# A change to a kernel

A Trainium2 kernel in raw Bass. Each change is traced through the code before it is run; then its result is given, and at the end why.

## The inputs

From the reference program:

~~~python
kernel_name = 'mk_prb_d1_jaxref_r2_8697a6'
~~~

The reference program's inputs, by name, type and shape:

~~~text
L0_attn_x: float32 [4, 1024, 1024]
L0_attn_Wq: float32 [1024, 1024]
L0_attn_bq: float32 [1024]
L0_attn_Wk: float32 [1024, 1024]
L0_attn_bk: float32 [1024]
L0_attn_Wv: float32 [1024, 1024]
L0_attn_bv: float32 [1024]
L0_attn_Wg: float32 [1024, 1024]
L0_attn_bg: float32 [1024]
L0_attn_Wo: float32 [1024, 1024]
L0_attn_bo: float32 [1024]
L0_attn_gn_w: float32 [1024]
L0_attn_gn_b: float32 [1024]
L0_attn_decay: float32 [16]
L0_ffn_weight: float32 [1024, 1024]
L0_ffn_bias: float32 [1024]
L0_ffn_x_tensor_scale: float32 []
~~~

## The kernel

This version passes the check below. Parts that the changes do not touch are left out, as marked.

~~~python
from contextlib import ExitStack
import numpy as np
import concourse.bass as bass
from concourse import mybir
F32 = mybir.dt.float32
F16 = mybir.dt.float16
BF16 = mybir.dt.bfloat16
I32 = mybir.dt.int32
ALU = mybir.AluOpType
ACT = mybir.ActivationFunctionType
AX_X = mybir.AxisListType.X
ds = bass.ds
P = 128
BATCH, SEQ, E = 4, 1024, 1024
HEADS = 16
HD = E // HEADS
PAIRS = HEADS // 2
KT = E // P
HK = KT // 2
GROUP = 512
CH = GROUP // P
GROUPS = BATCH * SEQ // GROUP
VW = HD + 1
SUB = 64
SUBS = GROUP // SUB
BLK = 16
NB = GROUP // BLK
# ... lines 28 to 33 left out
SLICES = 2 * len(MATS)
BATCHES = PAIRS // 2 + 1
# ... lines 36 to 40 left out
START, FIRST, SECOND, THIRD, MIDDLE, TAIL = range(6)
QUANTIZE = (SECOND, THIRD)
BODIES = (0, CH, CH, CH, CH * (GROUPS - 3), CH)
# ... lines 44 to 51 stand in the diff
    "gated": (1, 2, 2, 2, 2, 0), "y_ready": (1, 2, 2, 2, 2, 0),
    "xn_ready": (4, 1, 1, 1, 1, 0), "xq_ready": (1, 1, 1, 1, 1, 0),
    "xhi_ready": (8, 1, 1, 1, 1, 0), "xlo_ready": (1, 1, 1, 1, 1, 0), "xT_full": (8, 0, 0, 0, 0, 0), "xnT_ready": (8, 0, 0, 0, 0, 0),
# ... lines 55 to 67 stand in the diff
PRIMED_POOL = ("gated", "y_ready", "xlo_ready")
PRIMED_SP = ("out_stored", "xq_moved", "xqf_moved", "x_moved")
PRIMED = PRIMED_PE + PRIMED_ACT + PRIMED_DVE + PRIMED_POOL + PRIMED_SP
def at(name, phase, body, k):
    unit = 16 if name in DMA else 1
    if phase == START:
        return ((name in PRIMED) + k) * unit
    base = PER[name][START] + sum(PER[name][f] * BODIES[f] for f in range(FIRST, phase))
# ... lines 76 to 94 stand in the diff
    elif phase == TAIL:
        for i in range(CH):
            body(TAIL, i, 0, i, GROUPS)
    else:
        group = {SECOND: 1, THIRD: 2}[phase]
        with eng.Fori(0, BODIES[phase]) as i:
            body(phase, i, group % 2, i, group)
def build(nc, a):
    with ExitStack() as ctx:
        def sb(name, shape, dt=F32):
            return ctx.enter_context(nc.sbuf_tensor(name, shape, dt))
        def bank(name):
            return ctx.enter_context(nc.psum_tensor(name, [P, GROUP], F32))
        xnT = sb("xnT", [P, 2, 2, KT, GROUP], F16)
        yT = sb("yT", [P, 2, 2, PAIRS, GROUP], F16)
        wo = sb("wo", [P, 2, KT, E], F16)
        wf = sb("wf", [P, KT, E], BF16)
# ... lines 112 to 119 stand in the diff
        lam = sb("lam", [P, PAIRS])
        out_bias = sb("out_bias", [P, E])
        cols = sb("cols", [P, 7])
        maxs = sb("maxs", [P, 53])
        alls = sb("alls", [P, 53])
        found = sb("found", [P, BATCHES, 2, 7])
        back = sb("back", [P, BATCHES, 2, 7])
# ... lines 127 to 131 left out
        kT = sb("kT", [P, GROUP])
        kparts = sb("kparts", [P, 2, GROUP], F16)
        qparts = sb("qparts", [P, 2, GROUP], F16)
        v_bias = sb("v_bias", [P, E])
        qT = sb("qT", [P, 2, GROUP])
        gate = sb("gate", [P, 2, GROUP])
        kn = sb("kn", [P, CH, 2, HD])
        v1 = sb("v1", [P, CH, 4, VW])
        probs = sb("probs", [P, 2, CH, P])
        state = sb("state", [P, SUBS, VW])
        gn = sb("gn", [P, GROUP])
        work = sb("work", [P, GROUP])
# ... lines 144 to 147 left out
        xm = sb("xm", [P, GROUP])
        xq = sb("xq", [P, E], BF16)
        xhl = sb("xhl", [P, 2, E], F16)
        ftile = sb("ftile", [P, E])
# ... lines 152 to 158 stand in the diff
        x_r6, w_ts, w_r6, ffn_scale, out_scale, y_gain, y_least = (col(i) for i in range(7))
        const = {name: consts[:, first:first + n] for name, (first, n) in CONSTS.items()}
        ident, ages, causal, pos, dec_h, dec_c, left, x_ts = (const[name] for name in (
            "ident", "ages", "causal", "pos", "dec_h", "dec_c", "left", "ts"))
        bias = const["bias"].rearrange("p (n r) -> p n r", n=4)
        gnp = const["gnp"].rearrange("p (n r) -> p n r", n=2)
# ... lines 165 to 168 left out
        four = ctx.enter_context(nc.psum_tensor("four", [P, 4, GROUP], F32))
        sc = [four[:, 0], four[:, 1]]
        ao = [four[:, 2], four[:, 3]]
        s = {name: ctx.enter_context(nc.semaphore(name)) for name in PER}
        const_in = ctx.enter_context(nc.semaphore("const_in"))
        bias_in = ctx.enter_context(nc.semaphore("bias_in"))
        raw_in = [ctx.enter_context(nc.semaphore(f"raw_in{c}")) for c in range(SLICES)]
        stored = [ctx.enter_context(nc.semaphore(f"stored{c}")) for c in range(SLICES)]
        bounded = ctx.enter_context(nc.semaphore("bounded"))
        summed = ctx.enter_context(nc.semaphore("summed"))
        sums_read = ctx.enter_context(nc.semaphore("sums_read"))
        ones_set = ctx.enter_context(nc.semaphore("ones_set"))
        row_max = ctx.enter_context(nc.semaphore("row_max"))
        row_turned = ctx.enter_context(nc.semaphore("row_turned"))
        f_in = [ctx.enter_context(nc.semaphore(f"f_in{j}")) for j in range(2)]
        f_spread = ctx.enter_context(nc.semaphore("f_spread"))
        f_turned = ctx.enter_context(nc.semaphore("f_turned"))
        scales = ctx.enter_context(nc.semaphore("scales"))
        s["scale_step"] = ctx.enter_context(nc.semaphore("scale_step"))
        hi_done = ctx.enter_context(nc.semaphore("hi_done"))
        lo_done = ctx.enter_context(nc.semaphore("lo_done"))
        masked = ctx.enter_context(nc.semaphore("masked"))
        ages_scaled = ctx.enter_context(nc.semaphore("ages_scaled"))
        tables = ctx.enter_context(nc.semaphore("tables"))
        x_in = [ctx.enter_context(nc.semaphore(f"x_in{j}")) for j in range(CH)]
        xq1_kept = ctx.enter_context(nc.semaphore("xq1_kept"))
        xq1_back = ctx.enter_context(nc.semaphore("xq1_back"))
        late_in = [ctx.enter_context(nc.semaphore(f"late_in{j}")) for j in range(2)]
        late_out = [ctx.enter_context(nc.semaphore(f"late_out{j}")) for j in range(2)]
        bias_sum = ctx.enter_context(nc.semaphore("bias_sum"))
# ... lines 199 to 204 stand in the diff
        raw = wf[:].rearrange("p a b -> p (a b)").bitcast(F32), yT[:, 1].rearrange("p a b c -> p (a b c)").bitcast(F32)
        raw = [raw[c // 4][:, c % 4 * E:(c % 4 + 1) * E] for c in range(SLICES)]
        def halves(b, c):
            if b == 0 and c < 4:
                return wring[:, c].rearrange("p b k x -> p b (k x)")
            return wo[:, :, c, :]
# ... lines 211 to 216 stand in the diff
        slice_sums = ao[0][:, GROUP - SLICES:GROUP]
        xs = [xt[:], probs[:].rearrange("p a b c -> p (a b c)"), ftile[:], qT[:].rearrange("p a b -> p (a b)")]
        x_banks = [four[:, 2], four[:, 3], four[:, 0], four[:, 1], tp[0], tp[1], mm[0], mm[1]]
        late_x = [xqT[:, 0], xnT[:, 1, 0].rearrange("p k t -> p (k t)").bitcast(BF16).rearrange(
            "p (c k t) -> p c k t", c=CH, k=KT)]
        late_bufs = [xt, ftile]
        late_banks = [sc, ao]
        late_res = probs[:].rearrange("p a b c -> p (a b c)")
        def increment(bk, k):
# ... lines 226 to 228 left out
            first = CH * SUB + c % 2 * VW
            return sc[c // 2][:, first:first + VW]
        block = ctx.enter_context(nc.Block())
        def waiter(eng, phase, body):
            return lambda name, k: eng.wait_ge(s[name], at(name, phase, body, k))
        @block.sync
        def _(sp):
            for name in PRIMED_SP:
                sp.sem_inc(s[name], 16)
# ... lines 238 to 252 left out
                sp.dma_start(xs[t], a["x"][t * P:(t + 1) * P, :]).then_inc(x_in[t], 16)
            for c in range(SLICES):
# ... lines 255 to 261 stand in the diff
                def load_x(ahead):
                    first = group * GROUP + GROUP + q * P + ahead * P
                    sp.dma_start(xt[:], a["x"][ds(first, P), :]).then_inc(s["x_loaded"], 16)
                def load_f():
                    sp.dma_start(ftile[:], a["w_f"][f_rows, :]).then_inc(s["f_loaded"], 16)
                def load_f_raw(t):
                    if t > 1:
                        sp.wait_ge(s["f_max"], at("f_max", START, 0, t - 1))
# ... lines 270 to 272 left out
                def move_x_parts():
                    w("xlo_ready", 1)
                    for j in range(2):
                        sp.dma_start(xnT[:, 1 - parity, j, :, ds(q * P, P)], xhl[:, j, :], transpose=True)\
                          .then_inc(s["x_moved"], 16)
# ... lines 278 to 283 stand in the diff
                      .then_inc(s["xqf_moved"], 16)
                def load_slice(u, n):
                    w(f"mm{n % 2}_full", mm_use(u, n))
# ... lines 287 to 299 left out
                def load_residual(body):
                    sp.wait_ge(s["res_biased"], at("res_biased", TAIL, body, 0))
                    sp.dma_start(late_res, a["x"][ds((GROUPS - 1) * GROUP + body * P, P), :])\
                      .then_inc(s["res_loaded"], 16)
                def load_late(j, body):
                    sp.wait_ge(late_out[j], 16 * body)
                    sp.dma_start(late_bufs[j][:], a["out"][ds(j * GROUP + body * P, P), :]).then_inc(late_in[j], 16)
                def store_late(j):
                    w("late_ready", j + 1)
                    sp.dma_start(a["out"][ds(j * GROUP + i * P, P), :], late_bufs[j][:]).then_inc(late_out[j], 16)
# ... lines 310 to 320 left out
                if phase == TAIL:
# ... lines 322 to 330 left out
                    sp.dma_start(a["out"][rows, :], res[:]).then_inc(s["out_stored"], 16)
                    return
                if phase == FIRST:
# ... lines 334 to 373 left out
                    load_fs(F_TILES[i][1])
                    if i == 1:
# ... lines 376 to 381 stand in the diff
                w("out_stored", 0)
                sp.dma_start(res[:], a["x"][rows, :]).then_inc(s["res_loaded"], 16)
# ... lines 384 to 416 stand in the diff
                load_raw(1, c)
                store_parts(0, c)
            for phase in (FIRST, SECOND, THIRD, MIDDLE, TAIL):
                if phase == SECOND:
                    sp.wait_ge(s["xq_moved"], at("xq_moved", SECOND, 0, 0))
# ... lines 422 to 434 stand in the diff
                sp.wait_ge(late_out[j], 16 * CH)
        @block.gpsimd
        def _(pool):
            for name in PRIMED_POOL:
                pool.sem_inc(s[name], 1)
# ... lines 440 to 445 left out
            pool.wait_ge(tables, 1)
            nc.gpsimd.tensor_tensor(dmask[:], dmask[:], causal.unsqueeze(1).broadcast_to([P, HEADS, SUB]),
# ... lines 448 to 454 stand in the diff
                    nc.gpsimd.tensor_tensor(parts[:, 1], full, parts[:, 0], ALU.subtract)\
                      .then_inc(s["kq_split"], 1)
                def decay_q(u):
                    w("kq_split", 2 * u + 2)
                    factor = qfac[:, ds(q * 2 + u, 1), :].broadcast_to([P, CH, P])
                    nc.gpsimd.tensor_tensor(qT[:, u].rearrange("p (c t) -> p c t", c=CH),
# ... lines 461 to 474 stand in the diff
                def add_biases():
                    w("res_loaded", 1)
                    if phase == TAIL:
                        w("out_stored", 0)
                    nc.gpsimd.tensor_tensor(res[:], late_res if phase == TAIL else res[:], out_bias[:],
                                            ALU.add).then_inc(s["res_biased"], 1)
                def bias_v(j):
                    w("mm1_free", j + 1)
                    pool.sem_inc(pool_turn, 1)
                    out = v1[:, 2 * j:2 * j + 2, :, 0:HD]
                    rows = v_bias[:, ds(q * (2 * P), 2 * P)].rearrange("p (h d) -> p h d", d=HD)
                    nc.gpsimd.tensor_tensor(out, out, rows.unsqueeze(1).broadcast_to([P, 2, 4, HD]), ALU.add)\
                      .then_inc(s["v_ready"], 1)
# ... lines 488 to 514 stand in the diff
                act.sem_inc(s[name], 1)
            act.wait_ge(const_in, 16)
            nc.scalar.activation(kfac[:], dec_h, ACT.Exp, scale=left)
# ... lines 518 to 521 left out
            def copy_x_hi(t, j):
                w("xT_full", 2 * t + j + 1)
                nc.scalar.activation(xnT[:, 0, 0, j * HK:(j + 1) * HK, t * P:(t + 1) * P],
                                     x_banks[2 * t + j][:].rearrange("p (k t) -> p k t", k=HK),
                                     ACT.Copy).then_inc(s["xhi_ready"], 1)
            def square(b, slices):
                for c in slices:
# ... lines 529 to 534 left out
                    nc.scalar.activation(halves(b, c)[:, 0].bitcast(BF16), raw[c], ACT.Square,
                                         accum_out=maxs[:, at_slice:at_slice + 1]).then_inc(bounded, 1)
            def scale_of(b, c):
                return o_up[:, c:c + 1] if b == BATCHES - 1 else up[:, b, c // 4, c % 4:c % 4 + 1]
            def split_hi(b, slices):
                act.wait_ge(scales, b + 2 if b else slices[0] // 4 + 1)
                for c in slices:
                    nc.scalar.activation(halves(b, c)[:, 0], raw[c], ACT.Copy, scale=scale_of(b, c)).then_inc(hi_done, 1)
# ... lines 543 to 550 left out
            def body(phase, i, parity, q, group):
                w = waiter(act, phase, i)
                uses = bank_uses(phase)
                def pair(u):
                    return ds(q * 2 + u, 1)
                def evacuate(u, n):
                    use = g_use(phase, u) if n == 3 else mm_use(u, n)
# ... lines 558 to 563 left out
                    if n % 2 == 0:
                        nc.scalar.activation((kparts, None, qparts)[n][:, 0], mm[0][:], ACT.Identity,
                                             bias=bias[:, n, pair(u)], scale=down[:, n, pair(u)])
                    nc.scalar.activation(dst, mm[n % 2][:], ACT.Silu if n == 3 else ACT.Identity,
                                         bias=bias[:, n, pair(u)], scale=down[:, n, pair(u)])\
                      .then_inc(s[f"mm{n % 2}_free"], 1)
                def x_hi():
                    w("x_moved", 0)
                    w("xn_ready", 1)
                    nc.scalar.activation(xhl[:, 0], xt[:], ACT.Copy).then_inc(s["xhi_ready"], 1)
                def decay_k(u):
                    bk, use = uses[f"k{u}"]
                    w(f"t{bk}_full", use)
                    for h in range(2):
                        last = nc.scalar.activation(
                            kn[:, :, h, :], tp[bk][:].rearrange("p (c h d) -> p c h d", c=CH, h=2)[:, :, h, :],
                            ACT.Copy, scale=kfac[:, ds(q * 4 + 2 * u + h, 1)])
                    last.then_inc(s[f"t{bk}_free"], 1)
                def evacuate_v(j):
                    w("within", 0)
                    w("mm1_full", j + 1)
                    act.sem_inc(act_turn, 1)
# ... lines 586 to 590 left out
                def copy_v(u):
                    bk, use = uses[f"v{u}"]
# ... lines 593 to 598 stand in the diff
                        for h in range(2):
                            g = h * CH + c
                            last = nc.scalar.activation(
                                work[:, c * P + h * HD:c * P + (h + 1) * HD], ao[h][:, c * VW:c * VW + HD],
                                ACT.Identity, bias=gs[:, 1, g:g + 1], scale=gs[:, 4, g:g + 1])
# ... lines 604 to 636 stand in the diff
                evacuate(0, 1)
                if i:
                    affine(1, 1)
# ... lines 640 to 666 left out
        def _(dve):
            for name in PRIMED_DVE:
                dve.sem_inc(s[name], 1)
            here = {"phase": START, "body": 0, "n": 0, "scale_n": 0}
            def then(ins):
# ... lines 672 to 675 left out
                else:
                    ins.then_inc(s["step"], 1)
                    dve.wait_ge(s["step"], at("step", here["phase"], here["body"], here["n"]))
# ... lines 679 to 726 left out
            def x_lo(t, j):
                w("xhi_ready", 2 * t + j + 1)
                parts = (xnT[:, 0, i, j * HK:(j + 1) * HK, t * P:(t + 1) * P] for i in range(2))
                hi, lo = parts
                V.tensor_tensor(lo, x_banks[2 * t + j][:].rearrange("p (k t) -> p k t", k=HK), hi, ALU.subtract)\
                 .then_inc(s["xnT_ready"], 1)
# ... lines 733 to 750 left out
            def slice_scales(b, us, number):
                z, low, high = (f[:, b, us, :] for f in (found, back, up))
                count = us.stop - us.start
# ... lines 754 to 763 left out
                V.tensor_tensor(kq(bias), kq(bias), kq_high, ALU.mult).then_inc(scales, 1)
# ... lines 765 to 789 left out
            def split_lo(b, slices):
                for c in slices:
                    dve.wait_ge(hi_done, SLICES * b + c + 1)
                    scale = o_up[:, c:c + 1] if b == BATCHES - 1 else up[:, b, c // 4, c % 4:c % 4 + 1]
# ... lines 794 to 800 left out
            for j, src in enumerate((gnp[:, 0, :], gnp[:, 1, :], bias[:, 3, :], bias[:, 0, :], bias[:, 2, :])):
                last = V.tensor_reduce(maxs[:, EXTRA + j:EXTRA + j + 1], src, AX_X, ALU.max,
                                       apply_absolute_value=True)
# ... lines 804 to 810 stand in the diff
            then(V.reciprocal(x_r6, x_r6))
            for t in range(CH):
# ... lines 813 to 842 left out
            dve.wait_ge(bias_sum, 1)
            assert here["n"] == PER["step"][START], ("start", here["n"])
# ... lines 845 to 851 stand in the diff
                then(V.tensor_reduce(w_ts, f_max_turned, AX_X, ALU.max))
                then(V.tensor_scalar(w_ts, w_ts, 1.0 / (F8_MAX * F4_MAX), None, ALU.mult))
                then(V.tensor_scalar(w_r6, w_ts, F4_MAX, None, ALU.mult))
                then(V.tensor_tensor(ffn_scale, w_ts, x_ts, ALU.mult))
                then(V.reciprocal(w_r6, w_r6))
            def body(phase, i, parity, q, group):
                w = waiter(dve, phase, i)
                enter(phase, i)
                uses = bank_uses(phase)
                if phase == TAIL:
                    for j in range(2):
                        dve.wait_ge(late_in[j], 16 * (i + 1))
# ... lines 864 to 887 left out
                def states(u):
                    bk, use = uses[f"u{u}"]
# ... lines 890 to 899 left out
                    V.scalar_tensor_tensor(pair, state[:, SUBS - 1], decay, increment(bk, SUBS - 1),
                                           ALU.mult, ALU.add).then_inc(s[f"t{bk}_free"], 1)
# ... lines 902 to 988 left out
                else:
                    f_half(1)
                    emit_half(w, 1, "mm1", 5)
# ... lines 992 to 999 stand in the diff
                        then(V.tensor_copy(ls[:, 17:18], ls[:, 15:16]))
                assert here["n"] == PER["step"][phase], (phase, here["n"])
            def emit_half(w, h, bank, use, after=None):
                o = half(res, h)
                if after:
                    w(f"{after}_free", use)
                if h == 0:
                    w("res_biased", 1)
                w(f"{bank}_full", use)
                V.scalar_tensor_tensor(o, banks[bank][:], out_scale, o, ALU.mult, ALU.add)\
                 .then_inc(s[f"{bank}_free"], 1)
            def emit_linear(w, h, bank, use, after=None, after_use=None):
                o = half(res, h)
                if after:
                    w(f"{after}_free", after_use)
                w(f"{bank}_full", use)
                V.scalar_tensor_tensor(o, banks[bank][:], ffn_scale, o, ALU.mult, ALU.add)\
                 .then_inc(s[f"{bank}_free"], 1)
# ... lines 1018 to 1024 left out
        def _(pe):
            for name in PRIMED_PE:
                pe.sem_inc(s[name], 1)
            MM = nc.tensor.matmul
# ... lines 1029 to 1035 stand in the diff
            pe.wait_ge(row_max, 1)
            for j in range(NEXTRA):
                last = nc.tensor.transpose(turned[:, j * P:(j + 1) * P], spread[:, j * P:(j + 1) * P], ident)
            last.then_inc(row_turned, 1)
            for t in range(CH):
                w("xn_ready", t + 1)
                if t == 2:
                    pe.wait_ge(ones_set, 1)
# ... lines 1044 to 1050 left out
            def finish_half(w, parity, q, h, bank, use):
                w(f"{bank}_free", use - 1)
                out = banks[bank]
                y = yT[:, 1 - parity]
                n = 0
                for k in range(KT):
                    for yj, wj in ((0, 0), (0, 1), (1, 0)):
                        last = MM(out[:], y[:, yj, k, ds(q * P, P)],
                                  wo[:, wj, k, h * GROUP:(h + 1) * GROUP], start=(n == 0), stop=(n == 3 * KT - 1))
                        n += 1
                last.then_inc(s[f"{bank}_full"], 1)
# ... lines 1062 to 1067 left out
            def finish_linear(w, parity, q, h, bank, use):
                w(f"{bank}_free", use - 1)
                pe.wait_ge(s["xqf_moved"], at("xqf_moved", MIDDLE, 0, 0))
                linear(banks[bank][:], xqT[:, 1 - parity], q, h).then_inc(s[f"{bank}_full"], 1)
            def body(phase, i, parity, q, group):
                w = waiter(pe, phase, i)
                uses = bank_uses(phase)
# ... lines 1075 to 1081 stand in the diff
                def add_late(j):
                    if i:
                        w("late_ready", j - 1)
                    for h in range(2):
                        linear(late_banks[j][h], late_x[j], q, h).then_inc(s["late_full"], 1)
                if phase == TAIL:
                    pe.wait_ge(s["xq_moved"], i * 16 + at("xq_moved", TAIL, 0, 1 - CH))
                    add_late(0)
                    if i:
                        add_late(1)
# ... lines 1092 to 1098 stand in the diff
                    finish_half(w, parity, q, 0, "mm0", 1)
                    finish_half(w, parity, q, 1, "t0", 1)
                    return
                def project(u, n):
                    use = g_use(phase, u) if n == 3 else mm_use(u, n)
# ... lines 1104 to 1117 left out
                    last.then_inc(s[f"mm{n % 2}_full"], 1)
                def project_v(j):
# ... lines 1120 to 1132 left out
                    last.then_inc(s["mm1_full"], 1)
                def transpose_kv(u, which, src, evacuated):
                    bk, use = uses[f"{which}{u}"]
                    w(f"mm{evacuated}_free", mm_use(u, evacuated))
                    w(f"t{bk}_free", use - 1)
                    for c in range(CH):
                        last = nc.tensor.transpose(tp[bk][:, c * P:(c + 1) * P], src[:, c * P:(c + 1) * P], ident)
                    last.then_inc(s[f"t{bk}_full"], 1)
                def scores(u):
                    w("kq_split", 2 * u + 2)
                    w("probs_ready", u)
                    pe.sem_inc(pe_turn, 1)
                    for c in range(CH):
                        for kj, qj in ((0, 0), (0, 1), (1, 0)):
                            for par in range(2):
                                for h in range(2):
                                    r, out = slice(h * HD, (h + 1) * HD), slice(par * SUB, (par + 1) * SUB)
                                    at_t = slice(c * P + par * SUB, c * P + (par + 1) * SUB)
                                    last = MM(sc[h][out, c * SUB:(c + 1) * SUB], kparts[r, kj, at_t],
                                              qparts[r, qj, at_t], start=(kj + qj == 0), stop=(kj == 1))
                    last.then_inc(s["scores_full"], 1)
                def v_head(u, h):
# ... lines 1155 to 1164 stand in the diff
                    pe.sem_inc(pe_turn, 1)
                    for k in range(SUBS):
                        rows, c = slice(k % 2 * SUB, (k % 2 + 1) * SUB), k // 2
# ... lines 1168 to 1170 left out
                    last.then_inc(s[f"t{bk}_full"], 1)
                tokens = lambda k: slice(k % 2 * SUB, (k % 2 + 1) * SUB)
                columns = lambda k: slice(k // 2 * VW, (k // 2 + 1) * VW)
                def attend_within(u):
                    w("normed", u)
                    pe.sem_inc(pe_turn, 1)
# ... lines 1177 to 1181 left out
                def attend_earlier(u):
# ... lines 1183 to 1186 left out
                    pe.sem_inc(pe_turn, 1)
# ... lines 1188 to 1192 left out
                    last.then_inc(s["attn_full"], 1)
                pe.wait_ge(s["xnT_ready"], 2 * CH)
                pe.wait_ge(s["x_moved"], group * (CH * 2 * 16) + 16)
# ... lines 1196 to 1198 left out
                    sum_slices(0, 4, 4)
                if phase == FIRST:
# ... lines 1201 to 1212 stand in the diff
                    project_v(1)
                project(1, 0)
                scores(0)
                if phase == FIRST and i:
# ... lines 1217 to 1223 stand in the diff
                else:
                    project(0, 3)
                if phase == FIRST and i == 0:
                    pe.wait_ge(sums_read, 2)
                    sum_slices(1, 0, SLICES)
                state_increments(0)
# ... lines 1230 to 1236 stand in the diff
                    transpose_kv(1, "v", vT, 1)
                project(1, 3)
# ... lines 1239 to 1244 left out
                    return
                pe.wait_ge(s["y_ready"], group * (2 * CH) + 1)
# ... lines 1247 to 1258 stand in the diff
                if phase == MIDDLE:
                    finish_linear(w, parity, q, 1, "mm1", 6)
            run_phase(pe, FIRST, body)
# ... lines 1262 to 1264 left out
def kernel(**inputs):
# ... lines 1266 to 1306 left out
    a["parts"] = nc.dram_tensor("parts", (4, PAIRS + 2, P, 2 * KT * P), F16, kind="Internal").ap()
    a["xq1"] = nc.dram_tensor("xq1", (P, CH * KT * P), BF16, kind="Internal").ap()
# ... lines 1309 to 1312 left out
~~~

## The check

Each version is built for the chip and then run in the instruction-level simulator with its race detector on. The run must end, and the outputs must be finite and agree with the reference within bounds. A version can fail by a data race, a semaphore race, a deadlock, NaN or inf, wrong values, a read of memory that it has not written, or a refusal by the build. The simulator fills memory that was never written with NaN and refuses most reads of bytes that still belong to an earlier tile.

## Change 1, to the kernel above

~~~diff
--- before.py
+++ after.py
@@ -44,8 +44,10 @@
 PER = {
     "mm0_full": (1, 4, 5, 5, 5, 1), "mm0_free": (1, 4, 5, 5, 5, 1),
     "mm1_full": (1, 4, 5, 5, 6, 1), "mm1_free": (1, 4, 5, 5, 6, 1),
-    "t0_full": (0, 5, 4, 4, 4, 1), "t0_free": (1, 5, 4, 4, 4, 1),
-    "t1_full": (0, 3, 2, 2, 3, 1), "t1_free": (1, 3, 2, 2, 3, 1),
+    "t0_full": (-1, 5, 2, 2, 2, 1), "t0_free": (0, 5, 2, 2, 2, 1),
+    "t1_full": (0, 3, 0, 0, 1, 1), "t1_free": (1, 3, 0, 0, 1, 1),
+    "k_joined": (0, 0, 2, 2, 2, 0), "kn_ready": (0, 0, 2, 2, 2, 0),
+    "nhi_ready": (1, 0, 2, 2, 2, 0), "n_split": (1, 0, 2, 2, 2, 0), "n_joined": (1, 0, 2, 2, 2, 0), "gn_ready": (1, 0, 2, 2, 2, 0),
     "scores_full": (0, 2, 2, 2, 2, 0), "probs_ready": (1, 2, 2, 2, 2, 0),
     "v_ready": (0, 0, 2, 2, 2, 0), "kq_split": (0, 4, 4, 4, 4, 0), "qdec_ready": (0, 2, 2, 2, 2, 0),
     "attn_full": (1, 2, 2, 2, 2, 0), "gstats": (0, 2, 2, 2, 2, 0), "within": (0, 2, 2, 2, 2, 0), "normed": (1, 2, 2, 2, 2, 0),
@@ -55,13 +57,14 @@
     "f_max": (1, 2, 0, 0, 0, 0),
     "res_biased": (0, 0, 1, 1, 1, 1), "out_ready": (0, 0, 1, 1, 1, 1), "late_full": (0, 0, 0, 0, 0, 4), "late_added": (0, 0, 0, 0, 0, 4), "late_ready": (0, 0, 0, 0, 0, 2),
     "xqf_ready": (0, 0, 1, 1, 0, 0), "xqf_moved": (1, 0, 1, 1, 0, 0), "f_loaded": (0, 0, 1, 1, 0, 0),
+    "k_moved": (0, 0, 2, 2, 2, 0), "n_moved": (2, 0, 4, 4, 4, 0),
     "xq_moved": (1, 1, 1, 1, 1, 0), "x_moved": (1, 2, 2, 2, 2, 0),
     "x_loaded": (1, 1, 1, 1, 1, 0), "res_loaded": (0, 0, 1, 1, 1, 1),
     "out_stored": (1, 0, 1, 1, 1, 1),
     "w_k": (0, 2, 2, 2, 2, 0), "w_v": (0, 2, 2, 2, 2, 0), "w_q": (0, 2, 2, 2, 2, 0), "w_g": (0, 2, 2, 2, 2, 0),
     "step": (23, 82, 106, 104, 84, 0),
 }
-DMA = {"xq_moved", "xqf_moved", "f_loaded", "x_moved", "x_loaded", "res_loaded", "out_stored", "w_k", "w_v", "w_q", "w_g"}
+DMA = {"k_moved", "n_moved", "xq_moved", "xqf_moved", "f_loaded", "x_moved", "x_loaded", "res_loaded", "out_stored", "w_k", "w_v", "w_q", "w_g"}
 PRIMED_PE = ("mm0_full", "mm1_full", "attn_full")
 PRIMED_ACT = ("mm0_free", "mm1_free", "t0_free", "t1_free", "normed")
 PRIMED_DVE = ("probs_ready", "xq_ready", "f_max")
@@ -76,19 +79,24 @@
     return body * (PER[name][phase] * unit) + (base + k) * unit
 def bank_uses(phase):
     if phase == FIRST:
-        t0, t1 = ("k0", "u0", "v1", "u1", "g1"), ("v0", "k1", "g0")
+        t0, t1 = ("g1", "k0", "u0", "v1", "u1"), ("v0", "k1", "g0")
     else:
-        t0, t1 = ("k0", "u0", "u1", "g1"), ("k1", "g0")
+        t0, t1 = ("u0", "u1"), ()
     return {n: (0, i + 1) for i, n in enumerate(t0)} | {n: (1, i + 1) for i, n in enumerate(t1)}
 def g_use(phase, u):
     return mm_use(u, 3) if phase == FIRST else 3 + u
 def mm_use(u, n):
     return 2 * u + 1 + n // 2
-def run_phase(eng, phase, body):
+def n_use(phase, u):
+    return 0 if phase == FIRST else u + 1
+def run_phase(eng, phase, body, last_body=None):
     if phase == MIDDLE:
         for g in range(GROUPS - 3):
-            with eng.Fori(0, CH) as q:
+            alone = last_body and g == GROUPS - 4
+            with eng.Fori(0, CH - 1 if alone else CH) as q:
                 body(MIDDLE, q + g * CH, (g + 3) % 2, q, g + 3)
+            if alone:
+                last_body(MIDDLE, CH - 1 + g * CH, (g + 3) % 2, CH - 1, g + 3)
     elif phase == FIRST:
         for i in range(CH):
             body(FIRST, i, 0, i, 0)
@@ -112,8 +120,7 @@
         wring = sb("wring", [P, 4, 2, KT, P], F16)
         xqT = sb("xqT", [P, 2, CH, KT, P], BF16)
         consts = sb("consts", [P, NCONST])
-        ones = sb("ones", [P, P])
-        f_row = sb("f_row", [P, P])
+        nparts = sb("nparts", [P, 2, GROUP], F16)
         dmask = sb("dmask", [P, HEADS, SUB])
         qfac = sb("qfac", [P, PAIRS, P])
         kfac = sb("kfac", [P, HEADS])
@@ -152,7 +159,7 @@
         xqf = sb("xqf", [P, E], BF16)
         res = sb("res", [P, E])
         ls = sb("ls", [P, 20])
-        qs = sb("qs", [P, 5, 2 * NB])
+        qs = probs[:].rearrange("p a b c -> p (a b) c")[:, 0:5, SUB:SUB + 2 * NB]
         EXTRA, FMAX = SLICES * BATCHES, SLICES * BATCHES + 5
         col = lambda i: cols[:, i:i + 1]
         extra_max = lambda i: alls[:, EXTRA + i:EXTRA + i + 1]
@@ -199,6 +206,7 @@
         pe_turn = ctx.enter_context(nc.semaphore("pe_turn"))
         v_bias_in = ctx.enter_context(nc.semaphore("v_bias_in"))
         act_turn = ctx.enter_context(nc.semaphore("act_turn"))
+        sp_turn = ctx.enter_context(nc.semaphore("sp_turn"))
         pool_turn = ctx.enter_context(nc.semaphore("pool_turn"))
         wrap_stored = ctx.enter_context(nc.semaphore("wrap_stored"))
         v_ones = ctx.enter_context(nc.semaphore("v_ones"))
@@ -211,6 +219,9 @@
         NEXTRA = FMAX - EXTRA
         f_bufs = [ftile, res]
         vT = xqf[:].bitcast(F32)
+        once = nparts[:].rearrange("p a b -> p (a b)").bitcast(F32)
+        ones, f_row = once[:, 0:P], once[:, P:2 * P]
+        k_turned = kT[:].bitcast(F16).rearrange("p (a t) -> p a t", a=2)
         spread = gate[:].rearrange("p a b -> p (a b)")[:, 0:NEXTRA * P]
         turned = four[:, 0:2].rearrange("p b x -> p (b x)")[:, 0:NEXTRA * P]
         f_max_turned = ao[0][:, CH * VW:CH * VW + P]
@@ -255,7 +266,13 @@
                 load_raw(0, c)
             for dst, name in ((out_bias[:], "bo"), (res[:], "bf")):
                 sp.dma_start(dst, a[name]).then_inc(bias_in, 16)
-            def body(phase, i, parity, q, group):
+            def reload_late():
+                sp.wait_ge(s["mm1_full"], at("mm1_full", MIDDLE, BODIES[MIDDLE] - 1, g_use(MIDDLE, 1)))
+                sp.dma_start(late_x[1].rearrange("p c k t -> p (c k t)"), a["xq1"]).then_inc(xq1_back, 16)
+                sp.wait_ge(s["x_loaded"], at("x_loaded", TAIL, 0, 0))
+                for j in range(2):
+                    sp.dma_start(late_bufs[j][:], a["out"][j * GROUP:j * GROUP + P, :]).then_inc(late_in[j], 16)
+            def body(phase, i, parity, q, group, last=False):
                 w = waiter(sp, phase, i)
                 rows = ds(group * GROUP - GROUP + q * P, P) if phase != FIRST else None
                 f_rows = ds(q * (2 * P) + (phase - SECOND) * P, P) if phase in QUANTIZE else None
@@ -278,6 +295,16 @@
                 def move_x():
                     sp.dma_start(xqT[:, 1 - parity, ds(q, 1)].rearrange("p a k t -> p (a k) t"), xq[:],
                                  transpose=True).then_inc(s["xq_moved"], 16)
+                def move_k(u):
+                    w("kq_split", 2 * u + 1)
+                    sp.sem_inc(sp_turn, 1)
+                    sp.dma_start(k_turned.rearrange("p a (c x) -> p (a c) x", x=P),
+                                 kparts[:].rearrange("p a t -> p (a t)"), transpose=True).then_inc(s["k_moved"], 16)
+                def move_n(u):
+                    w("n_split", n_use(phase, u))
+                    for j in range(2):
+                        sp.dma_start(yT[:, parity, j, ds(q * 2 + u, 1), :].rearrange("p a (c t) -> p (a c) t", t=P),
+                                     nparts[:, j], transpose=True).then_inc(s["n_moved"], 16)
                 def move_f():
                     w("xqf_ready", 1)
                     sp.dma_start(wf[:, :, f_rows], xqf[:], transpose=True)\
@@ -376,6 +403,8 @@
                         sp.wait_ge(stored[5], 16)
                         sp.dma_start(a["parts"][1, PAIRS + 1], a["parts"][1, 1]).then_inc(wrap_stored, 16)
                         sp.dma_start(v_bias[:], a["bv"]).then_inc(v_bias_in, 16)
+                    if i == CH - 1:
+                        move_n(1)
                     return
                 if phase in QUANTIZE:
                     sp.wait_ge(s["f_max"], at("f_max", SECOND, 0, 0))
@@ -384,33 +413,43 @@
                 if phase in QUANTIZE:
                     load_f()
                     load_slice(0, 0)
+                    move_k(0)
                     load_slice(0, 2)
                     load_gates()
                     move_x_parts()
                     w("xq_ready", 1)
                     load_x(1)
                     load_slice(1, 0)
+                    move_k(1)
                     load_v(0)
                     load_slice(1, 2)
                     load_v(1)
+                    move_n(0)
                     move_f()
                     move_x()
                     w("out_ready", 1)
                     sp.dma_start(a["out"][rows, :], res[:]).then_inc(s["out_stored"], 16)
+                    move_n(1)
                     return
                 load_slice(0, 0)
+                move_k(0)
                 load_slice(0, 2)
                 load_gates()
                 move_x_parts()
                 w("xq_ready", 1)
                 load_x(1)
                 load_slice(1, 0)
+                move_k(1)
                 load_v(0)
                 load_slice(1, 2)
                 load_v(1)
+                if last:
+                    reload_late()
+                move_n(0)
                 w("out_ready", 1)
                 sp.dma_start(a["out"][rows, :], res[:]).then_inc(s["out_stored"], 16)
                 move_x()
+                move_n(1)
             sp.wait_ge(s["xT_full"], at("xT_full", START, 0, 2))
             sp.dma_start(xt[:], a["x"][GROUP:GROUP + P, :]).then_inc(s["x_loaded"], 16)
             for c in range(4):
@@ -422,13 +461,7 @@
                     sp.dma_start(a["xq1"], xqT[:, 1].rearrange("p c k t -> p (c k t)")).then_inc(xq1_kept, 16)
                 if phase == THIRD:
                     sp.wait_ge(xq1_kept, 16)
-                if phase == TAIL:
-                    sp.wait_ge(s["attn_full"], at("attn_full", TAIL, 0, 0))
-                    sp.dma_start(late_x[1].rearrange("p c k t -> p (c k t)"), a["xq1"]).then_inc(xq1_back, 16)
-                    sp.wait_ge(s["x_loaded"], at("x_loaded", TAIL, 0, 0))
-                    for j in range(2):
-                        sp.dma_start(late_bufs[j][:], a["out"][j * GROUP:j * GROUP + P, :]).then_inc(late_in[j], 16)
-                run_phase(sp, phase, body)
+                run_phase(sp, phase, body, lambda *at_body: body(*at_body, last=True))
             for name in ("out_stored", "w_k", "w_v", "w_q", "w_g"):
                 sp.wait_ge(s[name], at(name, TAIL, CH, 0))
             for j in range(2):
@@ -448,7 +481,7 @@
                                     ALU.mult).then_inc(masked, 1)
             pool.wait_ge(bias_in, 16 * 2)
             nc.gpsimd.tensor_tensor(out_bias[:], out_bias[:], res[:], ALU.add).then_inc(bias_sum, 1)
-            def body(phase, i, parity, q, group):
+            def body(phase, i, parity, q, group, last=False):
                 w = waiter(pool, phase, i)
                 def split(n, full, parts):
                     w("mm0_free", n)
@@ -461,14 +494,41 @@
                                             qT[:, u].rearrange("p (c t) -> p c t", c=CH), factor,
                                             ALU.mult).then_inc(s["qdec_ready"], 1)
                 def gate_y(u):
-                    bk, use = bank_uses(phase)[f"g{u}"]
-                    w(f"t{bk}_free", use)
+                    if turns_n(u):
+                        w("gn_ready", n_use(phase, u))
+                    elif u:
+                        w("t0_free", PER["t0_free"][FIRST] + bank_uses(FIRST)["g1"][1])
+                    else:
+                        w("t1_free", bank_uses(FIRST)["g0"][1])
                     w("mm1_free", g_use(phase, u))
+                    if phase != FIRST:
+                        pool.sem_inc(pool_turn, 1)
                     hi, lo = (yT[:, parity, j, ds(q * 2 + u, 1), :].rearrange("p a t -> p (a t)") for j in range(2))
                     nc.gpsimd.tensor_tensor(hi, gn[:], gate[:, u], ALU.mult)
                     nc.gpsimd.tensor_tensor(gate[:, u], gn[:], gate[:, u], ALU.mult).then_inc(s["gated"], 1)
                     w("gated", u + 1)
+                    if phase != FIRST:
+                        pool.sem_inc(pool_turn, 1)
                     nc.gpsimd.tensor_tensor(lo, gate[:, u], hi, ALU.subtract).then_inc(s["y_ready"], 1)
+                def turns_n(u):
+                    return phase != FIRST or (i == CH - 1 and u == 1)
+                def split_n(u):
+                    w("nhi_ready", n_use(phase, u))
+                    nc.gpsimd.tensor_tensor(nparts[:, 1], work[:], nparts[:, 0], ALU.subtract).then_inc(s["n_split"], 1)
+                def join_n(u):
+                    w("n_moved", 2 * n_use(phase, u))
+                    pool.sem_inc(pool_turn, 1)
+                    hi, lo = (yT[:, parity, j, ds(q * 2 + u, 1), :].rearrange("p a t -> p (a t)") for j in range(2))
+                    nc.gpsimd.tensor_tensor(gn[:], hi, lo, ALU.add).then_inc(s["n_joined"], 1)
+                def join_k(u):
+                    w("t0_full", u)
+                    w("k_moved", u + 1)
+                    nc.gpsimd.tensor_tensor(kn[:].rearrange("p c h d -> p (c h d)"), k_turned[:, 0], k_turned[:, 1],
+                                            ALU.add).then_inc(s["k_joined"], 1)
+                def split_next_k():
+                    w("mm0_free", PER["mm0_free"][phase] + 1)
+                    nc.gpsimd.tensor_tensor(kparts[:, 1], kT[:], kparts[:, 0], ALU.subtract)\
+                      .then_inc(s["kq_split"], 1)
                 def x_lo():
                     w("xhi_ready", 1)
                     nc.gpsimd.tensor_tensor(xhl[:, 1], xt[:], xhl[:, 0], ALU.subtract).then_inc(s["xlo_ready"], 1)
@@ -488,27 +548,47 @@
                 if phase == TAIL:
                     add_biases()
                     return
-                split(1, kT[:], kparts)
-                if phase != FIRST:
-                    bias_v(0)
+                if phase == FIRST:
+                    split(1, kT[:], kparts)
+                    split(2, qT[:, 0], qparts)
+                    decay_q(0)
+                    x_lo()
+                    split(3, kT[:], kparts)
+                    split(4, qT[:, 1], qparts)
+                    decay_q(1)
+                    gate_y(0)
+                    if i == CH - 1:
+                        split_n(1)
+                        split_next_k()
+                        join_n(1)
+                    gate_y(1)
+                    return
+                bias_v(0)
                 split(2, qT[:, 0], qparts)
+                join_k(0)
+                bias_v(1)
                 decay_q(0)
                 x_lo()
-                if phase != FIRST:
-                    bias_v(1)
                 split(3, kT[:], kparts)
                 if phase == MIDDLE:
                     add_biases()
+                join_k(1)
                 split(4, qT[:, 1], qparts)
                 decay_q(1)
                 if phase in QUANTIZE:
                     add_biases()
+                split_n(0)
+                join_n(0)
                 gate_y(0)
+                split_n(1)
+                if not last:
+                    split_next_k()
+                join_n(1)
                 gate_y(1)
             for phase in (FIRST, SECOND, THIRD, MIDDLE, TAIL):
                 if phase == SECOND:
                     pool.wait_ge(v_bias_in, 16)
-                run_phase(pool, phase, body)
+                run_phase(pool, phase, body, lambda *at_body: body(*at_body, last=True))
         @block.scalar
         def _(act):
             for name in PRIMED_ACT:
@@ -593,6 +673,20 @@
                     w(f"t{bk}_full", use)
                     nc.scalar.activation(v1[:, :, 0:2, 0:HD], tp[bk][:].rearrange("p (c h d) -> p c h d", c=CH, h=2),
                                          ACT.Copy).then_inc(s[f"t{bk}_free"], 1)
+                def scale_k(u):
+                    w("k_joined", u + 1)
+                    for h in range(2):
+                        last = nc.scalar.activation(kn[:, :, h, :], kn[:, :, h, :], ACT.Copy,
+                                                    scale=kfac[:, ds(q * 4 + 2 * u + h, 1)])
+                    last.then_inc(s["kn_ready"], 1)
+                def n_hi(u):
+                    w("normed", u + 1)
+                    nc.scalar.activation(nparts[:, 0], work[:], ACT.Copy).then_inc(s["nhi_ready"], 1)
+                def affine_n(u, back=0):
+                    w("n_joined", n_use(phase, u - 2 * back))
+                    at_pair = ds(q * 2 + 1 + u - 2 * back, 1)
+                    nc.scalar.activation(gn[:], gn[:], ACT.Identity, bias=gnp[:, 1, at_pair],
+                                         scale=gnp[:, 0, at_pair]).then_inc(s["gn_ready"], 1)
                 def normalize(u):
                     w("gstats", u + 1)
                     for c in range(CH):
@@ -604,33 +698,37 @@
                     last.then_inc(s["normed"], 1)
                 def affine(u, back=0):
                     bk, use = bank_uses(phase)[f"g{u}"]
-                    w(f"t{bk}_full", 0 if back else use)
+                    w(f"t{bk}_full", use)
                     w("gated", u - 2 * back)
                     at_pair = ds(q * 2 + 1 + u - 2 * back, 1)
                     nc.scalar.activation(gn[:], tp[bk][:],
                                          ACT.Identity, bias=gnp[:, 1, at_pair], scale=gnp[:, 0, at_pair])\
                       .then_inc(s[f"t{bk}_free"], 1)
                 if phase == TAIL:
-                    affine(1, 1)
+                    affine_n(1, 1)
                     return
                 if phase == FIRST:
                     first_group(evacuate, affine, x_hi, copy_v, decay_k, normalize, i)
+                    if i == CH - 1:
+                        n_hi(1)
                     return
                 evacuate(0, 0)
                 evacuate_v(0)
-                affine(1, 1)
                 x_hi()
                 evacuate(0, 2)
-                decay_k(0)
+                affine_n(1, 1)
                 evacuate_v(1)
+                scale_k(0)
                 evacuate(1, 0)
                 evacuate(0, 3)
-                decay_k(1)
+                scale_k(1)
                 evacuate(1, 2)
                 normalize(0)
+                n_hi(0)
                 evacuate(1, 3)
-                affine(0)
+                affine_n(0)
                 normalize(1)
+                n_hi(1)
             def first_group(evacuate, affine, x_hi, copy_v, decay_k, normalize, i):
                 hi = lambda *slices: split_hi(i + 1, slices)
                 evacuate(0, 0)
@@ -804,7 +902,7 @@
             then(last)
             V.tensor_copy(spread.rearrange("p (j x) -> p j x", x=P),
                           maxs[:, EXTRA:FMAX].unsqueeze(2).broadcast_to([P, NEXTRA, P])).then_inc(row_max, 1)
-            V.memset(ones[:], 1.0).then_inc(ones_set, 1)
+            V.memset(ones, 1.0).then_inc(ones_set, 1)
             V.memset(state[:], 0.0)
             then(V.memset(v1[:], 1.0))
             then(V.tensor_scalar(x_r6, x_ts, F4_MAX, None, ALU.mult))
@@ -845,7 +943,7 @@
             def spread_f_max():
                 dve.wait_ge(s["f_max"], at("f_max", SECOND, 0, 0))
                 in_scales(lambda: then(V.tensor_reduce(w_ts, maxs[:, FMAX:FMAX + KT], AX_X, ALU.max)))
-                V.tensor_copy(f_row[:], w_ts.broadcast_to([P, P])).then_inc(f_spread, 1)
+                V.tensor_copy(f_row, w_ts.broadcast_to([P, P])).then_inc(f_spread, 1)
             def weight_scales():
                 dve.wait_ge(f_turned, 1)
                 dve.wait_ge(summed, BATCHES + 1)
@@ -992,8 +1090,8 @@
                     emit_done(w, "mm1_free", 5)
                 group_norm(1)
                 if phase == MIDDLE:
-                    emit_half(w, 1, "t1", 3)
-                    emit_linear(w, 1, "mm1", 6, "t1", 3)
+                    emit_half(w, 1, "t1", 1)
+                    emit_linear(w, 1, "mm1", 6, "t1", 1)
                     emit_done(w, "mm1_free", 6)
                 if phase == MIDDLE and parity == 0:
                     for _ in range(2):
@@ -1029,7 +1127,7 @@
             def sum_slices(b, first, count):
                 pe.wait_ge(bounded, SLICES * b + first + count)
                 at_batch = slice(SLICES * b + first, SLICES * b + first + count)
-                MM(slice_sums[:, first:first + count], ones[:], maxs[:, at_batch], start=True, stop=True)\
+                MM(slice_sums[:, first:first + count], ones, maxs[:, at_batch], start=True, stop=True)\
                     .then_inc(summed, 1)
             pe.wait_ge(const_in, 16)
             w = waiter(pe, START, 0)
@@ -1075,7 +1173,7 @@
                 def transpose_g(u, back=0):
                     bk, use = uses[f"g{u}"]
                     w("normed", u + 1 - 2 * back)
-                    w(f"t{bk}_free", -1 if back else use - 1)
+                    w(f"t{bk}_free", use - 1)
                     for c in range(CH):
                         last = nc.tensor.transpose(tp[bk][:, c * P:(c + 1) * P], work[:, c * P:(c + 1) * P], ident)
                     last.then_inc(s[f"t{bk}_full"], 1)
@@ -1092,7 +1190,7 @@
                     finish_linear(w, parity, q, 0, "mm1", 1)
                     finish_linear(w, parity, q, 1, "t1", 1)
                     if i == 0:
-                        transpose_g(1, 1)
+                        w("normed", 0)
                         pe.wait_ge(xq1_back, 16)
                         add_late(1)
                         pe.wait_ge(s["y_ready"], at("y_ready", TAIL, 0, 0))
@@ -1155,10 +1253,12 @@
                     return h if phase == FIRST else 2 * u + h
                 def state_increments(u):
                     bk, use = uses[f"u{u}"]
-                    for which in ("kv" if phase == FIRST else "k"):
-                        b, n = uses[f"{which}{u}"]
-                        w(f"t{b}_free", n)
-                    if phase != FIRST:
+                    if phase == FIRST:
+                        for which in "kv":
+                            b, n = uses[f"{which}{u}"]
+                            w(f"t{b}_free", n)
+                    else:
+                        w("kn_ready", u + 1)
                         w("v_ready", 2)
                     w(f"t{bk}_free", use - 1)
                     w("probs_ready", u + 1)
@@ -1201,12 +1301,12 @@
                     project(0, 1)
                 else:
                     project_v(0)
-                if phase != FIRST or i:
+                if phase == FIRST and i:
                     transpose_g(1, 1)
                 project(0, 2)
                 if phase == FIRST:
                     transpose_kv(0, "v", vT, 1)
-                transpose_kv(0, "k", kT, 0)
+                    transpose_kv(0, "k", kT[:], 0)
                 if phase == FIRST:
                     project(0, 3)
                 else:
@@ -1217,7 +1317,7 @@
                     w("normed", 0)
                     if i == CH - 1:
                         pe.wait_ge(f_spread, 1)
-                        nc.tensor.transpose(f_max_turned, f_row[:], ident).then_inc(f_turned, 1)
+                        nc.tensor.transpose(f_max_turned, f_row, ident).then_inc(f_turned, 1)
                     sum_slices(i + 1, 0, SLICES)
                 if phase == FIRST:
                     project(1, 1)
@@ -1230,7 +1330,8 @@
                 if phase == FIRST:
                     pe.wait_ge(sums_read, i + 3)
                 attend_within(0)
-                transpose_kv(1, "k", kT, 0)
+                if phase == FIRST:
+                    transpose_kv(1, "k", kT[:], 0)
                 project(1, 2)
                 attend_earlier(0)
                 if phase == FIRST:
@@ -1247,12 +1348,11 @@
                 if phase == SECOND:
                     pe.wait_ge(lo_done, SLICES * BATCHES)
                 finish_half(w, parity, q, 0, "mm0", 5)
-                transpose_g(0)
                 state_increments(1)
                 attend_within(1)
                 if phase == MIDDLE:
                     finish_linear(w, parity, q, 0, "mm1", 5)
-                    finish_half(w, parity, q, 1, "t1", 3)
+                    finish_half(w, parity, q, 1, "t1", 1)
                 else:
                     finish_half(w, parity, q, 1, "mm1", 5)
                 attend_earlier(1)
~~~

### Trace

1. Hunks in order.
 - Tables: the `PER` counts of t0 and t1 change; `k_joined`, `kn_ready`, `nhi_ready`, `n_split`, `n_joined`, `gn_ready` and the DMA semaphores `k_moved`, `n_moved` are new. `bank_uses`, `n_use` and a peeled `last_body` change too.
 - Buffers: `ones` and `f_row` move into `nparts`; `qs` becomes a view of `probs` columns 64..127; `k_turned` is a view of `kT`.
 - SP: `move_k`, `move_n`, `reload_late`.
 - Pool: `join_k`, `split_n`, `join_n`, `split_next_k`, new order.
 - ACT: `scale_k`, `n_hi`, `affine_n`, new order.
 - PE: the k and g transposes leave the groups after FIRST.
 - DVE: t1 use 1 in MIDDLE.

2. t0 counts. FIRST body 0 has no g1, so four fulls; base -1+5 = 4. Body 1 g1 waits free at 0+5+0 = 5: one primed plus four, met. Its full is -1+5+1 = 5, the fifth. After FIRST: fulls 4+15 = 19 = -1+20; frees 20 = 0+20. The g1 of body 3 leaves by DMA, as `turns_n` states. In SECOND only u0 and u1 use t0, two per body. In MIDDLE t1 has only `finish_half(..., "t1", 1)` and `emit_half(w, 1, "t1", 1)`. The counts hold.

3. n counts. In FIRST body 3 `n_use` is 0, and START holds 1 (`n_moved` 2, so 32). One increment each, two DMAs of 16: met exactly. SECOND body 0: `affine_n(1,1)` waits `n_joined` at 1+0; `join_n(0)` waits (2+2)*16 = 64. MIDDLE's last pair is consumed at TAIL with k = 0. These hold. Whether ACT runs its TAIL body once is in left-out lines; the old form incremented a t0 count there, and that count only balances with one run.

4. `kq_split`. FIRST gives 16, plus one from `split_next_k` = 17 = SECOND's k = 1. Each later body adds splits 2, 3, 4 and the next k. The peeled body omits the last, total balanced. It waits `mm0_free` at 5+1 (4+1 from FIRST), the next body's `evacuate(0, 0)`.

5. Does that wait close a cycle? Pool holds `join_n(1)` behind the next `evacuate(0, 0)`. ACT reaches it directly after `n_hi(1)`; PE's `project(0, 0)` needs the previous body's emits and the x moves, none of which needs `join_n(1)`. ACT then runs `evacuate_v(0)`, `x_hi`, `evacuate(0, 2)` before `affine_n(1,1)`; these use PE and DVE work available without Pool. `gate_y(1)` follows, then `bias_v(0)`. SP's `move_n(1)` needs `split_n(1)`, which precedes, and stands behind SP's `out_ready` wait, which does not need `join_n(1)`. No cycle.

6. k path. `move_k(u)` waits `kq_split` 2u+1, so Pool has finished reading `kT` before the DMA overwrites it. `join_k(u)` waits `t0_full` u (the previous state matmuls have read `kn`) and `k_moved`. ACT's `scale_k(0)` waits `k_joined` before `evacuate(1, 0)` rewrites `kT` and `kparts[:, 0]`; `scale_k(1)` precedes the next `evacuate(0, 0)`. `state_increments` waits `kn_ready`. WAR and RAW orders close.

7. Can `join_k(1)` stall for ever? It needs `state_increments(0)`: `kn_ready` 1, `v_ready` 2 (`bias_v(1)` is earlier on Pool) and `probs_ready`. It also needs `move_k(1)`, behind `w("xq_ready", 1)` on SP. If DVE quantized x only after the u = 1 scores, there would be a cycle, as `split(4)` follows `join_k(1)`. DVE's order lies in left-out lines, so nothing printed shows this cycle.

8. n path. `n_hi` and `split_n` read `work`; `normalize(1)` comes after `affine_n(0)`, whose `n_joined` follows both reads. `nparts` is rewritten by `n_hi(1)` after `n_joined(0)`, which follows `n_moved`. `gn`: `join_n` follows earlier gates on Pool, and `affine_n` follows `n_joined`, so losing the `gated` wait is covered. A DVE scratch use of `work` is not printed.

9. yT as landing place. Group g writes `yT[:, parity]`; from group 2 on, its last readers were `finish_half` in group g-1. `move_n(0)` at q = 0 waits on this body's `normed`, which follows matmuls later on PE; the Trainium skill states MATMULs complete in program order. Next group's readers wait `y_ready`. Layouts: `out[x, c, t] = in[t, c*128+x]`, the same form as `move_x`. `k_turned` gives token rows and (c, h, d) columns, as `kn` expects. All are f16, and every transpose is on SP, one stream; the Trainium skill forbids two streams at once.

10. `once`: 2048 bytes hold `ones` and `f_row`. Readers are `sum_slices` and the `f_row` transpose, all in FIRST before `scores(1)` on PE; `n_hi(1)` in body 3 waits a `normed` after `attn_full`. Closed.

11. `qs` in `probs`: 5 rows by 64 columns, 64..127. The scores fill `c*SUB` columns, 64 per chunk, and the mask is `[P, HEADS, SUB]`, so the left half suffices; the width of 1024 is what `xs[1]` and `late_res` need. The attend operands are left out. In START, DVE's `x_lo` waits on all `xhi_ready`, so x tile 1 has been read. `late_res` loads come after SP saw the last `xq_ready`. No overlap shown.

12. `reload_late`: `xnT[:, 1, 0]` is last read by `project(1, 3)`, mm1 use 4, which is awaited; group 7 moves new x into parity 0. `xt` waits `x_loaded`. At TAIL PE keeps `w("normed", 0)` before `add_late(1)` writes `ao`. Net space shrinks by 256 bytes.

13. Weighing: the printed counts, orders and layouts agree. The riskiest new access is `qs` inside `probs`, closed by the 64-column scores; next is `join_k(1)` behind `xq_ready`. Neither shows a fault in the printed lines, so a pass is forecast.

Verdict before the run: it passes the check (chance of passing: 70 in 100).

### Result

The version passed the check. It also gave the right result on a Trainium2 chip.

## Why change 1 passed

A near version failed with a data race:

~~~text
PsumBankConflict: PSUM bank conflict (core 0): PE WRITE(four) and the earlier Activation READ(four) both use PSUM bank 6, partitions 0-31, and nothing orders them: the earlier instruction is Activation instruction #1330 and engine PE is only synchronized with Activation instructions through #1322.
Prior Instruction I-5181 : ACT Activation out=[dt.float32@work_set+384:[[512, 128], [1, 64]]] in=[dt.float32@four_set+1219:[[2048, 128], [1, 64]], dt.float32@gs_set+11:[[56, 128], [1, 1]], dt.float32@gs_set+35:[[56, 128], [1, 1]], 0] func=ActivationFunctionType.Identity 
[cut]
~~~

From that version to this one:

~~~diff
--- before.py
+++ after.py
@@ -1191,4 +1191,5 @@
                     finish_linear(w, parity, q, 1, "t1", 1)
                     if i == 0:
+                        w("normed", 0)
                         pe.wait_ge(xq1_back, 16)
                         add_late(1)
~~~

The easiest place to break was the removal of `transpose_g(1, 1)` from PE's TAIL body. In the earlier passing kernel its `w("normed", u + 1 - 2 * back)` was a wait at k = 0. It kept the following `add_late(1)` from writing `late_banks[1]`, which is `ao`, while ACT still read it. The change puts `w("normed", 0)` in the same place. With GROUPS = 8 there are 32 bodies before TAIL, so it waits for 1 + 2 × 32 = 65, which the last `normalize(1)` completes.

The near version lacks only that line. Its message names an Activation read at `four_set+1219`: 2 × 512 + 3 × 65, so `ao[0]` at c = 3. The output `work_set+384` is 3 × 128, so h = 0. That is `normalize`, likely the last `normalize(1)`; the PE write is likely `add_late(1)`.

The remaining `xq1_back` wait does not cover it: `reload_late` only waits for the last body's `mm1_full` use 4, which can come before `normalize(1)`.

The message gives the deciding rule: PE write and ACT read of one bank and partition range need an order. The Trainium skill's PSUM page agrees, calling the collision a hardware error. The near version on a chip: not run.

The trace in hindsight. The forecast was right. Step 12 holds the deciding line, "PE keeps `w("normed", 0)` before `add_late(1)` writes `ao`", though step 13 ranks `qs` and `join_k(1)` as the risks instead.

Step 10's "all in FIRST" is too narrow: PE already waits `ones_set` in START, and `summed` is awaited at `BATCHES + 1` = 6 while the `sum_slices` calls printed in the body give five, so one reader likely stands in the left-out START lines. It comes earlier, so the step's conclusion holds. Recounted: t0 fulls 19 and frees 20 after FIRST, `n_moved` 64, `kq_split` 17, net space 2048 - 1024 - 1280 = -256 bytes.

Step 3 (ACT's TAIL body runs once), step 7 (DVE's order) and step 11 (attend operands) rest on left-out lines. Step 6's "WAR and RAW orders close" does not follow PE's `kparts` reads against `evacuate(1, 0)`, whose waits are partly left out.

The pass settles the deadlock doubt of step 7, and shows no reported conflict for `qs`.

To carry over. When a change removes a PE block, list the waits inside it and check which later PSUM write relied on them. Here a `normed` wait inside a removed transpose also ordered `add_late(1)` after ACT's reads of `ao`.
